# A change to a kernel

A Trainium2 kernel in raw Bass. Each change is traced through the code before it is run; then its result is given, and at the end why.

## The inputs

The reference program's inputs, by name, type and shape:

~~~text
x: float32 [8, 512, 512]
itok_B_0_15: int32 [8]
itok_B_34_63: int32 [8]
fside_Bx16xSxS_0: float32 [8, 16, 512, 512]
itok_B_0_7: int32 [8]
condB_dt: float32 [8]
mask_Bx1xSxS_bk0: bool [8, 1, 512, 512]
L0_cond_down_W: float32 [128, 512]
L0_cond_down_b: float32 [128]
L0_cond_up_W: float32 [512, 128]
L0_cond_up_b: float32 [512]
L0_cond_expert_W: float32 [16, 128, 128]
L0_cond_expert_b: float32 [16, 128]
L0_cond_domain_emb: float32 [16, 128]
L0_cond_ln_gamma: float32 [512]
L0_cond_ln_beta: float32 [512]
L1_cond_W_ada: float32 [512, 1024]
L1_cond_b_ada: float32 [1024]
L1_cond_Wq: float32 [512, 512]
L1_cond_bq: float32 [512]
L1_cond_Wk: float32 [512, 512]
L1_cond_bk: float32 [512]
L1_cond_Wv: float32 [512, 512]
L1_cond_bv: float32 [512]
L1_cond_Wo: float32 [512, 512]
L1_cond_bo: float32 [512]
L1_cond_W1: float32 [512, 2048]
L1_cond_b1: float32 [2048]
L1_cond_W2: float32 [2048, 512]
L1_cond_b2: float32 [512]
L1_cond_g2: float32 [512]
L1_cond_beta2: float32 [512]
L2_cond_Wi: float32 [8, 512, 2048]
L2_cond_bi: float32 [8, 2048]
L2_cond_Wo: float32 [8, 2048, 512]
L2_cond_bo: float32 [8, 512]
L2_cond_gamma: float32 [8, 512]
L2_cond_beta: float32 [8, 512]
L3_cond_A_grid: float32 [2, 512, 512]
L3_cond_B_grid: float32 [3, 512, 512]
~~~

## The kernel

This version passes the check below. Parts that the changes do not touch are left out, as marked.

~~~python
import math
from contextlib import ExitStack
import numpy as np
import concourse.bass as bass
from concourse import mybir
ALU = mybir.AluOpType
ACT = mybir.ActivationFunctionType
F32 = mybir.dt.float32
F16 = mybir.dt.float16
BF16 = mybir.dt.bfloat16
I32 = mybir.dt.int32
U8 = mybir.dt.uint8
LINKS_A = 18
LINKS_B = 134
P = 128
B, S, D = 8, 512, 512
T = S // P
C = D // P
NE0, A = 16, 128
H, HD = 16, 32
G = H // 4
FF = 2048
NF = FF // P
NE2 = 8
WS = 256.0
# ... lines 26 to 30 left out
    def __init__(self, order, unsignalled=(), preceding=None):
        self.uses = [0] * 8
        self.place = {}
        last = {bank: key for key, bank in preceding or order}
        self.first, seen = {}, set()
        for key, bank in order:
# ... lines 37 to 52 left out
HT = H * T
NQ = G * T
SLOTS_ALL = NQ + 4
# ... lines 56 to 66 stand in the diff
DVE_L0 = {5: (("stats0", 0), ("stats0", 1)), 6: (("stats0", 2), ("stats0", 3)),
          10: (("stats1", 0), ("stats1", 1)), 11: (("stats1", 2), ("stats1", 3))}
POOL_L0 = {2: (("up_bias",),), 9: (("rstd", 0),), 10: (("gain0", 0), ("gain0", 1)), 11: (("gain0", 2), ("gain0", 3)),
           14: (("rstd", 1),)}
OF_THIS = ("q", "k", "v", "R")
def attention_slots(final):
    order, ring = [], 0
    for u in range(SLOTS_ALL):
        if u < NQ:
            order += [(("S", u, i), i) for i in range(4)]
        for v, kb in pv_parts(u):
            if v % 2 == 0 and kb == 0:
                order.append((("ctx", v // 2), 7))
        keys = [("T", u - 2, 3)] if 1 < u <= NQ + 1 else []
        keys += [key for key in BESIDE.get(u, []) if not final or key[0] in OF_THIS] + ([("T", u - 1, i) for i in range(3)] if 0 < u <= NQ else [])
        for key in keys:
            order.append((key, 4 + ring % 3))
# ... lines 84 to 89 stand in the diff
    w2 = [(a["W2"][k * P:(k + 2) * P, :].rearrange("(k p) n -> p k n", p=P), k) for k in range(0, NF, 2)]
    return w1[:C] + w2[:2] + w1[C:C + 2] + w2[2:3] + w1[C + 2:] + w2[3:]
def staged(stage, late, i, at):
    v = stage[:, i, :] if i < C else late[:, i - C, :] if i < NS else stage[:, i - NS + 2, :]
    return v if isinstance(at, tuple) else v.rearrange("p (k n) -> p k n", k=2)
def staged_in(stage_in, i):
# ... lines 96 to 102 left out
def attention_order(final):
    order = [(("q", 0), 4), (("k", 0), 5), (("v", 0), 6), (("v", 1), 7)]
# ... lines 105 to 107 left out
def is_final(it):
    return isinstance(it, int)
def attention_pass(nc, a, ada_rows, x2_dram, sh):
    stage, late, stage_in, cols, cols_in = sh["stage"], sh["late"], sh["stage_in"], sh["cols"], sh["cols_in"]
    x1T, x1T_split, w_hi, w_split, x2_out = sh["hT"], sh["hT_split"], sh["w_hi"], sh["w_split"], sh["x2_out"]
    banks = Banks(attention_order(False), ("ctx",))
    banks_final = Banks(attention_order(True), ("ctx",), attention_order(False))
    with ExitStack() as ctx:
        def sb(name, shape, dt):
            return ctx.enter_context(nc.sbuf_tensor(name, shape, dt))
        def sem(name):
            return ctx.enter_context(nc.semaphore(name))
# ... lines 120 to 123 left out
        ident = sb("ident", [P, P], F32)
# ... lines 125 to 140 left out
        xT = [sb(f"xT_{h}", [P, C, S], F16) for h in ("hi", "lo")]
# ... lines 142 to 149 left out
        tiles = sh["w1_words"][:, 0:4 * NR, :]
# ... lines 151 to 158 left out
        hT = [ctx32[:, h * D // 2:(h + 1) * D // 2].bitcast(F16) for h in range(2)]
# ... lines 160 to 174 left out
        mv = sb("mv", [P, T, 2], F32)
        var = sb("var", [P, T], F32)
# ... lines 177 to 183 stand in the diff
        vec_later_in = sem("vec_later_in")
        dom_in = sem("dom_in")
# ... lines 186 to 213 left out
        g_split = sem("g_split")
# ... lines 215 to 236 left out
        carrier = sem("wait_carrier")
# ... lines 238 to 255 left out
        def claim(pe, it, key):
            bank, _, last = place(it, key)
            signal, per, k = read_by(last)
            if last[0] == "S":
                k += last[1] * T
            if last[0] == "T":
                k += last[1] * T // 2
            first = (banks_final if is_final(it) else banks).first[key]
            pe.wait_ge(signal, base.get(signal, 0) + it * per + (0 if first else k + 1))
            return psum[bank]
        def arrived(eng, it, key):
            bank, before, _ = place(it, key)
            eng.wait_ge(full[bank], it * banks.uses[bank] + before + 1)
            return psum[bank]
        def full_of(it, key):
            return full[place(it, key)[0]]
        def beside(it, u):
            return [key for key in BESIDE.get(u, []) if not is_final(it) or key[0] in OF_THIS]
        FIRST = [("xT", c) for c in range(C)] + [("down",), ("expert",)] + [("up", t) for t in range(T)]
        FIRST += [("x1T", c) for c in range(C)]
        FIRST_BANK = {key: i if i < 6 else i - 6 for i, key in enumerate(FIRST)}
# ... lines 277 to 407 left out
                l0_tile(pool, it, ("xT", C - 1))
# ... lines 409 to 453 left out
        def _(pe):
            begin(pe, "tensor")
            pe.wait_ge(ident_set, 3)
            def three(out, w, x, first, last):
                pe.matmul(out, w[0], x[0], start=first, stop=False)
                pe.matmul(out, w[0], x[1], start=False, stop=False)
                return pe.matmul(out, w[1], x[0], start=False, stop=last)
# ... lines 461 to 517 left out
            def sequence(it):
# ... lines 519 to 562 left out
                def values(v, kb):
# ... lines 564 to 571 left out
                    for i in range(4):
                        h = 4 * g + i
                        mm = pe.matmul(psum[7][HD * i:HD * i + HD, cols], v32[:, kb, h * HD:(h + 1) * HD],
# ... lines 575 to 577 left out
                def turn(u, i):
                    pe.wait_ge(prob_ready, 1 + it * HT + 4 * u + i + 1)
                    bank = claim(pe, it, ("T", u, i))
                    for t in range(T):
                        mm = pe.transpose(bank[:, t * P:(t + 1) * P], tiles[:, 4 * (u % NR) + i, t * P:(t + 1) * P],
                                          ident[:, :])
                    mm.then_inc(full_of(it, ("T", u, i)), 1)
                def out_products(c):
# ... lines 586 to 588 left out
                    for t in range(T):
                        if c == 0:
                            claim(pe, it, ("wo", t))
                        mm = three(psum[t][:, :], [x[:, c, t * P:(t + 1) * P] for x in xT],
# ... lines 593 to 618 left out
                        turn(u - 1, 2)
                for c in range(C):
# ... lines 621 to 626 stand in the diff
        @block.scalar
        def _(act):
            begin(act, "scalar")
            def l0_part(it, key):
                q = before_it(it)
                if key[0] == "xT":
                    bank = l0_tile(act, it, key)
                    act.activation(xT[0][:, key[1], :], bank[:, :], ACT.Copy).then_inc(x_hi, 1)
                if key[0] == "x1T":
                    bank = l0_tile(act, it, key)
                    act.activation(x1T[0][:, key[1], :], bank[:, :], ACT.Copy).then_inc(x1_hi, 1)
# ... lines 638 to 641 left out
                if key[0] == "expert":
                    act.wait_ge(expert_ready, q + 1)
                    act.wait_ge(g_split, q + 1)
# ... lines 645 to 678 left out
            def sequence(it):
                def take(key):
# ... lines 681 to 688 left out
                    elif name == "R":
# ... lines 690 to 693 left out
                        act.activation(rinv_T[:, :], bank[:, :], ACT.Copy).then_inc(rinv_T_ready, 1)
# ... lines 695 to 699 left out
                def context_hi(g):
                    act.wait_ge(ctx_ready, 1 + it * G + g + 1)
                    act.activation(xT[0][:, g, :], ctx32[:, :], ACT.Identity, bias=bv[:, g:g + 1]).then_inc(ctx_hi, 1)
                def evacuate(u, i):
                    bank = arrived(act, it, ("T", u, i))
                    act.wait_ge(pv_done, 1 + it * (NQ // 2) + max(0, u // 2 - 1))
                    act.activation(pT[:, (u // 2) % 2, i, :, (u % 2) * P:(u % 2 + 1) * P],
                                   bank[:, :].rearrange("p (t q) -> p t q", t=T), ACT.Copy).then_inc(pT_ready[1], 1)
                for u in range(SLOTS_ALL):
# ... lines 709 to 716 stand in the diff
                            h, j = 4 * (u // T) + i, u % T
                            act.wait_ge(scored, 1 + it * HT + 4 * u + i + 1)
# ... lines 719 to 807 left out
                    bank = l0_tile(dve, it, ("up", i))
# ... lines 809 to 954 left out
                        dve.scalar_tensor_tensor(out=sh["w1"][1][:, i, 0:2 * D], in0=stage[:, i, :], scalar=WS,
                                                 in1=sh["w1"][0][:, i, 0:2 * D], op0=ALU.mult, op1=ALU.subtract).then_inc(w_split, 1)
# ... lines 957 to 965 left out
STEPS = 2 * NF
LAG_DOWN = 2
NW = 6
# ... lines 969 to 972 left out
CHUNK = {k: (4 + 2 * k if k < NW else NF + k - 3) for k in range(NF)}
LAST_POOL = 3 + 14
KEPT = 4
NORM2 = 2 * NF - 9
def ffn_pass(nc, a, x2_dram, out, sh):
    stage, late, stage_in, cols, cols_in = sh["stage"], sh["late"], sh["stage_in"], sh["cols"], sh["cols_in"]
    w1, xT, w_hi, w_split = sh["w1"], sh["hT"], sh["w_hi"], sh["w_split"]
    order, ring = [], 0
    def in_ring(key):
        nonlocal ring
        order.append((key, 4 + ring % 4))
# ... lines 984 to 997 stand in the diff
            return ctx.enter_context(nc.sbuf_tensor(name, shape, dt))
        def sem(name):
            return ctx.enter_context(nc.semaphore(name))
        w2 = [sb(f"w2_{h}", [P, NF, D], F16) for h in ("hi", "lo")]
        wl = [sb(f"wl_{h}", [P, NW, 2 * D], F16) for h in ("hi", "lo")]
        raw = stage[:, 0:2, :]
        prod = stage[:, 2:4, :].rearrange("p n (h d) -> p (n h) d", h=2)
        tmp, outt = (stage[:, i, :].rearrange("p (h d) -> p h d", h=2) for i in (4, 5))
        x2_first = stage[:, C:C + 2, :].rearrange("p n (h d) -> p (n h) d", h=2)
        ident = sb("ident2", [P, P], F32)
        dmat = sb("dmat", [P, 10, P], F16)
        bi = sb("bi", [P, NF], F32)
        g2, beta2, b2, b1, dt, idx = (cols[n] for n in ("g2", "beta2", "b2", "b1", "dt", "idx"))
# ... lines 1011 to 1016 stand in the diff
        grid = sb("grid", [P, 3, D], F32)
        halo_w = sb("halo_w", [8, P], F16)
        halo = sb("halo", [8, T, D], F16)
        vsp, msp = ([late[:, i + j, :].bitcast(F16).rearrange("p (t d) -> p t d", t=T) for j in range(2)] for i in (4, 6))
        edge = sb("edge", [P, 4], F32)
        last_grid = [w.rearrange("p c f -> p (c f)").bitcast(F32).rearrange("p (h t d) -> p h t d", h=2, t=T)[:, half, :, :]
                     for w in (w1[0][:, :, :], w1[1][:, :, :]) for half in range(2)] + [prod[:, :, :]]
        last_prod = [w[:, :, :].rearrange("p k d -> p (k d)").bitcast(F32) for w in w2]
        last_ghost = sb("last_ghost", [P, 6], F32)
        half_id, minus_half_id, minus_id = (x2[:, 0, i * P:(i + 1) * P] for i in range(3))
        stats = sb("stats2", [P, T, 6], F32)
        mv = sb("mv2", [P, T, 2], F32)
# ... lines 1029 to 1041 stand in the diff
        chunk_hi = sem("chunk_hi")
        chunk_split = sem("chunk_split")
# ... lines 1044 to 1051 stand in the diff
        acc_full = sem("acc_full")
        x3_ready = sem("x3_ready")
        x3b_ready = sem("x3b_ready")
        r_ready = sem("r_ready")
        x2b_ready = sem("x2b_ready")
        h2_ready = sem("h2_ready")
# ... lines 1058 to 1063 left out
        y_done = sem("y_part_done")
# ... lines 1065 to 1079 left out
        carrier = sem("ffn_wait_carrier")
# ... lines 1081 to 1084 left out
        def begin(eng, name):
            for s in BEGUN[name]:
                eng.sem_inc(s, 1)
        def is_last(it):
            return isinstance(it, int) and it == B - 1
        def is_first(it):
            return isinstance(it, int) and it == 0
# ... lines 1092 to 1098 stand in the diff
                    pe.wait_ge(signal, base[signal] + (it - 1) * per + k + 1)
                elif not is_first(it):
                    pe.wait_ge(signal, base[signal] + (it - 1) * per)
            elif not is_first(it) or not banks.first[key] or signal in base:
                pe.wait_ge(signal, base.get(signal, 0) + it * per + (0 if banks.first[key] else k + 1))
            return psum[bank]
        def arrived(eng, it, key):
            bank, before, _ = banks.place[key]
            eng.wait_ge(full[bank], it * banks.uses[bank] + before + 1)
            return psum[bank]
        def full_of(key):
            return full[banks.place[key][0]]
        def downs(n):
            return n + 1 - n // NF
        PIECES, PIECE_OF_ROW = [], {}
# ... lines 1114 to 1120 left out
        HALF_OF_W1 = 1 + max(i for i, (_, at) in enumerate(weight_pieces(a)) if isinstance(at, tuple))
# ... lines 1122 to 1138 left out
        def _(sp):
            for i in range(NS, len(PIECES)):
# ... lines 1141 to 1144 left out
                signal, _ = staged_in(stage_in, i)
                sp.dma_start(PIECES[i][1], PIECES[i][0]).then_inc(signal, 16)
            sp.dma_start(dmat[:, :, :], a["dmat"]).then_inc(dmat_in, 16)
            sp.dma_start(halo_w[:, :], a["halo"]).then_inc(dmat_in, 16)
            sp.wait_ge(idx_clipped, 1)
            def sequence(it):
                e = sp.value_load(idx[0:1, 0:1] if is_first(it) else idx[0:1, bass.ds(it, 1)], min_val=0, max_val=NE2 - 1)
                def load_chunk(k):
                    sp.wait_ge(chunk_split, 1 + it * NF + max(0, k - 1))
# ... lines 1154 to 1159 left out
                def load_next_x2():
                    sp.wait_ge(x2b_ready, it * T + T)
                    if is_first(it):
                        sp.wait_ge(w_split, C + 2)
                    nxt = (it + 1) % B
# ... lines 1165 to 1175 stand in the diff
                if not is_first(it):
                    loads += [(ALPHA[t - 1] if t else -1, 1, stencil_load, (sp, it - 1, "alpha", t)) for t in range(T)]
                    loads += [(BETA[t - 1] if t else ALPHA[-1], 1, stencil_load, (sp, it - 1, "beta", t)) for t in range(T)]
# ... lines 1179 to 1189 stand in the diff
        def alpha_products(pool, it, t):
            pool.wait_ge(f_ready, it * T + t + 1)
# ... lines 1192 to 1198 left out
        def beta_products(pool, it, t):
            pool.wait_ge(beta_in, (it * T + t + 1) * 32)
            pool.wait_ge(alpha_done, it * T + T)
            pool.wait_ge(y_done, 1 + it * T + t)
# ... lines 1203 to 1205 left out
            pool.tensor_tensor(prod[:, 2, :], prod[:, 1, :], prod[:, 0, :], ALU.subtract).then_inc(beta_prod, 1)
            pool.tensor_tensor(prod[:, 3, :], prod[:, 1, :], prod[:, 0, :], ALU.add).then_inc(beta_prod, 1)
        def move_x2(pool, src, t):
            pool.tensor_tensor(x2[:, t, :], src[:, t, :], b2[:, :], ALU.add).then_inc(x2b_ready, 1)
        @block.gpsimd
        def _(pool):
            begin(pool, "gpsimd")
            pool.memset(ident[:, :], 0.0).then_inc(ident_set, 1)
# ... lines 1214 to 1220 stand in the diff
            for t in range(T):
# ... lines 1222 to 1232 stand in the diff
                for t in range(0 if is_last(it) else T):
                    pool.wait_ge(r_ready, 1 + it * T + t + 1)
# ... lines 1235 to 1240 left out
            for dst, k in ((half_id, 0.5), (minus_half_id, -0.5), (minus_id, -1.0)):
                pool.tensor_scalar(dst, ident[:, :], k, None, ALU.mult).then_inc(last_pool, 1)
# ... lines 1243 to 1252 left out
        def stencil(pe, bank, t, rows_beside, begins=True):
# ... lines 1254 to 1261 left out
            for i, (w, x) in enumerate(terms):
                mm = pe.matmul(bank[:, :], w, x, start=begins and i == 0, stop=(i == len(terms) - 1))
# ... lines 1264 to 1270 left out
        def _(pe):
            def three(out, w, x, first, last):
# ... lines 1273 to 1301 stand in the diff
                        pe.wait_ge(w_split, PIECE_OF_ROW[n] + 1)
                    pe.wait_ge(g_split, 1 + it * STEPS + n + 1)
                    w = [x[:, k, :] for x in w2] if n < NF else [x[:, k % NW, D:2 * D] for x in wl]
                    for t in range(T):
                        if n == 0 and t == 0:
                            pe.wait_ge(r_ready, 1 + it * T)
                        mm = three(psum[t][:, :], [x[:, n % 4, t * P:(t + 1) * P] for x in gT], w, k == 0, k == NF - 1)
                        if k == NF - 1:
# ... lines 1310 to 1322 stand in the diff
                        pe.sem_inc(full_of(("L3", t)), 1)
                        return
# ... lines 1325 to 1328 left out
                    stencil(pe, bank, t, True).then_inc(full_of(("L3", t)), 1)
                for half in range(2):
                    if half:
# ... lines 1332 to 1361 stand in the diff
            sequence(B - 1)
            def last_stencil(t, rows, ends):
# ... lines 1364 to 1368 left out
                for i, (w, x) in enumerate(terms):
                    mm = pe.matmul(psum[t][:, :], w, x, start=False, stop=ends and i == len(terms) - 1)
                if ends:
                    mm.then_inc(full[t], 1)
            pe.wait_ge(last_pool, 3)
            for t in range(T):
# ... lines 1375 to 1379 left out
                for i, (w, x) in enumerate(terms):
                    mm = pe.matmul(psum[t][:, :], w, x, start=i == 0, stop=False)
# ... lines 1382 to 1392 left out
        def alpha_hi(act, it, t):
            act.wait_ge(alpha_prod, it * 12 + 3 * t + 3)
            act.activation(msp[0][:, t, :], prod[:, 1, :], ACT.Copy).then_inc(grid_hi, 1)
            act.wait_ge(v_ready, it * T + t + 1)
            act.activation(vsp[0][:, t, :], tmp[:, 0, :], ACT.Copy).then_inc(grid_hi, 1)
        @block.scalar
        def _(act):
            begin(act, "scalar")
            def piece_hi(i):
                _, src, hi, _ = PIECES[i]
                act.wait_ge(*staged_in(stage_in, i))
                act.activation(hi, src, ACT.Copy, scale=WS).then_inc(w_hi, 1)
# ... lines 1405 to 1417 stand in the diff
                    func, vec = (ACT.Gelu_apprx_sigmoid, b1) if n < NF else (ACT.Gelu, bi)
                    act.activation(g32[:, n % 2, :], bank[:, :], func, scale=1.0 / WS,
                                   bias=vec[:, n % NF:n % NF + 1]).then_inc(gelu_ready, 1)
                    if is_first(it):
                        if n == 1:
                            act.wait_ge(sh["x2_out"], 1 + B * 64)
                        for i in PIECE_AT.get(n, ()):
                            piece_hi(i)
                    for k in range(NF):
                        if CHUNK[k] == n:
                            act.wait_ge(chunk_in[k % 2], (it * (NF // 2) + k // 2 + 1) * 16)
                            if k >= NW:
                                act.wait_ge(down_done, it * (STEPS - 2) + downs(NF + k - NW))
                            act.activation(wl[0][:, k % NW, :], raw[:, k % 2, :], ACT.Copy, scale=WS)\
                                .then_inc(chunk_hi, 1)
                    if n in ALPHA and not is_first(it):
# ... lines 1434 to 1441 stand in the diff
            sequence(B - 1)
            for t in range(T + 2):
                if t < T:
                    act.wait_ge(last_m2_ready, t + 1)
                    act.activation(msp[0][:, t, :], last_views(t)[1][0], ACT.Copy).then_inc(last_m2_hi, 1)
                    act.wait_ge(last_w_ready, t + 1)
                    act.activation(vsp[0][:, t, :], tmp[:, 0, :], ACT.Copy).then_inc(last_w_hi, 1)
# ... lines 1449 to 1453 left out
        def _(dve):
# ... lines 1455 to 1526 left out
            def total(it, row, t):
                s = tmp[:, 0, :]
                r = it - 1
                dve.wait_ge(y_done, 1 + r * T + t + 1)
# ... lines 1531 to 1538 left out
            dve.wait_ge(cols_in, 16 * len(cols))
            dve.tensor_scalar(idx[:, :], idx[:, :], 0, NE2 - 1, ALU.max, ALU.min).then_inc(idx_clipped, 1)
            def piece_lo(i):
                _, src, hi, lo = PIECES[i]
                dve.wait_ge(w_hi, i + 1)
# ... lines 1544 to 1562 stand in the diff
                    if n >= 4 and (n - 4) % NF != NF - 1:
                        dve.wait_ge(down_done, it * (STEPS - 2) + downs(n - 4))
                    link(dve.tensor_copy(gT[0][:, n % 4, :], g32[:, n % 2, :]))
                    dve.tensor_tensor(gT[1][:, n % 4, :], g32[:, n % 2, :], gT[0][:, n % 4, :], ALU.subtract)\
                        .then_inc(g_split, 1)
                    if is_first(it):
                        for i in PIECE_AT.get(n, ()):
                            piece_lo(i)
                    for k in range(NF):
                        if CHUNK[k] == n:
                            dve.wait_ge(chunk_hi, it * NF + k + 1)
                            dve.scalar_tensor_tensor(out=wl[1][:, k % NW, :], in0=raw[:, k % 2, :], scalar=WS,
                                                     in1=wl[0][:, k % NW, :], op0=ALU.mult, op1=ALU.subtract)\
                                .then_inc(chunk_split, 1)
# ... lines 1577 to 1583 left out
                    if is_last(it):
                        continue
                    if n == NORM2:
                        dve.wait_ge(x2_in, it * 16 + 16)
                        norm_stats(link, x2n, range(T))
                    if n == NORM2 + 1:
# ... lines 1590 to 1599 stand in the diff
            def residual(it, t):
                dve.wait_ge(acc_full, it * 2 * T + T + t + 1)
                dve.wait_ge(x3b_ready, it * T + t + 1)
                dve.scalar_tensor_tensor(out=f[:, t, :], in0=psum[t][:, :], scalar=1.0 / WS, in1=x2[:, t, :],
# ... lines 1604 to 1628 left out
            def last_products(t):
# ... lines 1630 to 1674 left out
                dve.tensor_tensor(vsp[1][:, t, :], w, vsp[0][:, t, :], ALU.subtract).then_inc(last_split, 1)
            for t in range(T + 2):
                if t < T:
                    last_products(t)
                if t == 0:
                    last_stats((2, 3))
                if t >= 2:
                    dve.wait_ge(full[t - 2], B + 1)
                    dve.wait_ge(out_ready, 1 + (B - 1) * T + t - 2)
                    dve.scalar_tensor_tensor(out=tmp[:, 1, :], in0=psum[t - 2][:, :], scalar=dt[:, B - 1:B],
                                             in1=f[:, t - 2, :], op0=ALU.mult, op1=ALU.add).then_inc(step_ready, 1)
def four_layers(nc, a, out):
    ada_rows = nc.dram_tensor("ada_rows", (B, 2 * D), F32).ap()
    x2 = nc.dram_tensor("x2_rows", (B, S, D), F32).ap()
    with ExitStack() as ctx:
        stage = ctx.enter_context(nc.sbuf_tensor("stage", [P, 6, 2 * D], F32))
        late = ctx.enter_context(nc.sbuf_tensor("late", [P, 8, 2 * D], F32))
        shapes = [(n, [P, D], F32) for n in ("g2", "beta2", "b2")] + [("b1", [P, NF], F32), ("dt", [P, B], F32), ("idx", [1, B], I32)]
        cols = {n: ctx.enter_context(nc.sbuf_tensor(n, shape, dtype)) for n, shape, dtype in shapes}
        stage_in = [ctx.enter_context(nc.semaphore(f"stage{i}_in")) for i in range(NS + 1)]
        w1_words = ctx.enter_context(nc.sbuf_tensor("w1_words", [P, 16, D], F32))
# ... lines 1696 to 1703 stand in the diff
def stencil_blocks():
    d1, d2 = np.zeros((S, S)), np.zeros((S, S))
    for i in range(1, S - 1):
# ... lines 1707 to 1720 left out
def laid_out(inputs):
    w = {n: np.ascontiguousarray(np.asarray(v)) for n, v in inputs.items()}
    col = lambda v: v.reshape(-1, P).T
    half = D // 2
# ... lines 1725 to 1757 left out
~~~

## The check

Each version is built for the chip and then run in the instruction-level simulator with its race detector on. The run must end, and the outputs must be finite and agree with the reference within bounds. A version can fail by a data race, a semaphore race, a deadlock, NaN or inf, wrong values, a read of memory that it has not written, or a refusal by the build. The simulator fills memory that was never written with NaN and refuses most reads of bytes that still belong to an earlier tile.

## Change 1, to the kernel above

~~~diff
--- before.py
+++ after.py
@@ -56,11 +56,11 @@
 NR = 3
 def pv_parts(u):
     return [(v, kb) for v in range(NQ // 2) for kb in range(T) if 2 * v + 3 + kb // 2 == u]
-BESIDE = {0: [("v", 2), ("xT", 0), ("xT", 1)], 1: [("v", 3), ("xT", 2), ("xT", 3)],
+BESIDE = {0: [("xT", 0), ("xT", 1), ("v", 2)], 1: [("xT", 2), ("xT", 3), ("v", 3)],
           2: [("down",), ("q", 1)], 3: [("expert",), ("k", 1)], 4: [("up", 0), ("up", 1)],
           5: [("R", 0), ("up", 2), ("up", 3)], 6: [("q", 2)], 7: [("k", 2)], 9: [("R", 1)], 10: [("q", 3)],
           11: [("k", 3)], 13: [("R", 2)], 17: [("R", 3)]}
-ACT_AFTER = {0: 3, 1: 3, 2: 3, 3: 2, 5: 0, 6: 3, 9: 0, 10: 3, 13: 0, 17: 0}
+ACT_AFTER = {0: 2, 1: 2, 2: 3, 3: 2, 5: 0, 6: 3, 9: 0, 10: 3, 13: 0, 17: 0}
 DVE_AFTER = {4: 2, 5: 2}
 ACT_L0 = {8: (("scale0", 0), ("scale0", 1)), 9: (("scale0", 2), ("scale0", 3)),
           13: (("scale1", 0),), 14: (("scale1", 1),), 16: (("scale1", 2), ("scale1", 3))}
@@ -84,6 +84,7 @@
             ring += 1
     return order
 NS = 12
+AHEAD = 2
 PIECE_AT = {0: (4, 5), **{n: (n + 5,) for n in range(1, 11)}}
 def weight_pieces(a):
     w1 = [(a["W1"][c * P:(c + 1) * P, half * 1024:(half + 1) * 1024], (c, half)) for half in range(2) for c in range(C)]
@@ -177,7 +178,7 @@
         rstd = sb("rstd", [P, T], F32)
         shift = sb("shift", [P, T], F32)
         newt = sb("newt", [P, T], F32)
-        psum = [ctx.enter_context(nc.psum_tensor(f"bank{i}", [P, S], F32)) for i in range(8)]
+        psum = sh["psum"]
         full = [sem(f"bank{i}_full") for i in range(8)]
         raw_in = [sem(f"raw{i}_in") for i in range(6)]
         vec_in = sem("vec_in")
@@ -621,6 +622,15 @@
                     l0_products(it, ("x1T", c))
                 out_products(2)
                 out_products(3)
+                if is_final(it):
+                    for n in range(AHEAD):
+                        for c in range(C):
+                            if n == 0:
+                                pe.wait_ge(x1T_split, (it + 2) * C)
+                                pe.wait_ge(w_split, c + 1)
+                            mm = three(psum[4 + n][:, :], [w[:, c, n * P:(n + 1) * P] for w in sh["w1"]],
+                                       [x[:, c, :] for x in x1T], c == 0, c == C - 1)
+                        mm.then_inc(sh["ups_ahead"], 1)
             with pe.Fori(0, B - 1) as it:
                 sequence(it)
             sequence(B - 1)
@@ -709,8 +719,8 @@
                     if 1 < u <= NQ + 1:
                         evacuate(u - 2, 3)
                     for i in range(5):
-                        if i == ACT_AFTER.get(u, 4):
-                            for key in beside(it, u):
+                        for key in beside(it, u):
+                            if i == (3 if key[0] == "v" else ACT_AFTER.get(u, 4)):
                                 take(key)
                         if i < 4 and u < NQ:
                             tile = tiles[:, 4 * (u % NR) + i, :]
@@ -984,14 +994,12 @@
         ring += 1
     for n in range(STEPS):
         if n == NF:
-            order += [(("x3T", c), c) for c in range(C)]
+            order.append((("x3T", 0), 0))
             in_ring(("L3", 0))
             in_ring(("L3", 1))
         in_ring(("up", n))
         if n in STENCIL:
             in_ring(("L3", STENCIL[n]))
-    for c in range(C):
-        in_ring(("h2T", c))
     banks = Banks(order)
     with ExitStack() as ctx:
         def sb(name, shape, dt):
@@ -1011,6 +1019,8 @@
         l2_rows = sb("l2_rows", [P, 3, D], F32)
         x2n, x2 = (late[:, i:i + 2, :].rearrange("p n (h d) -> p (n h) d", h=2) for i in (0, 2))
         h2 = sb("h2", [P, T, D], F32)
+        x3_halves = h2[:, :, :].rearrange("p t d -> p (t d)").bitcast(F16).rearrange("p (h t d) -> p h t d", h=2, t=T)
+        h2_halves = [stage[:, 2 + i, :].bitcast(F16).rearrange("p (t d) -> p t d", t=T) for i in range(2)]
         f = sb("f", [P, T, D], F32)
         g32 = sb("g32", [P, 2, S], F32)
         gT = [sb(f"g2T_{h}", [P, 4, S], F16) for h in ("hi", "lo")]
@@ -1029,13 +1039,12 @@
         var = sb("var2", [P, T], F32)
         rstd = sb("rstd2", [P, T], F32)
         newt = sb("newt2", [P, T], F32)
-        psum = [ctx.enter_context(nc.psum_tensor(f"ffn_bank{i}", [P, S], F32)) for i in range(8)]
+        psum = sh["psum"]
         full = [sem(f"ffn_bank{i}_full") for i in range(8)]
         idx_clipped = sem("idx_clipped")
         dmat_in = sem("dmat_in")
         halo_in = sem("halo_in")
         ident_set = sem("ffn_ident_set")
-        zeroed = sem("zeroed")
         x2_in = sem("x2_in")
         rows_in = sem("rows_in")
         chunk_in = [sem(f"chunk{i}_in") for i in range(2)]
@@ -1044,8 +1053,8 @@
         alpha_in = sem("alpha_grids_in")
         beta_in = sem("beta_grids_in")
         hi_done = sem("ffn_hi_done")
-        h2T_split = sem("h2T_split")
-        x3T_split = sem("x3T_split")
+        splits_and_zeroed = sem("splits_and_halo_zeroed")
+        transposed_in = [sem("transposed_hi_in"), sem("transposed_lo_in")]
         gelu_ready = sem("gelu_ready")
         g_split = sem("ffn_g_split")
         down_done = sem("down_done")
@@ -1092,7 +1101,7 @@
         def claim(pe, it, key):
             bank, _, last = banks.place[key]
             k = last[1]
-            signal, per = {"h2T": (h2T_split, C), "x3T": (x3T_split, C), "up": (gelu_ready, STEPS),
+            signal, per = {"x3T": (splits_and_zeroed, 2 * T), "up": (gelu_ready, STEPS),
                            "L3": (sum_ready, T)}[last[0]]
             if last[0] == "L3":
                 if not is_first(it) and not banks.first[key]:
@@ -1165,11 +1174,22 @@
                     sp.dma_start(x2n[:, :, :], x2_dram[nxt].rearrange("(t p) d -> p t d", p=P)).then_inc(x2_in, 16)
                 def load_halo():
                     sp.wait_ge(alpha_done, it * T)
-                    sp.wait_ge(zeroed, 1)
                     for k, part in enumerate((*vsp, *msp)):
                         sp.dma_start(halo[k:k + 1, 1:T, :], part[P - 1:P, 0:T - 1, :]).then_inc(halo_in, 16)
                         sp.dma_start(halo[4 + k:5 + k, 0:T - 1, :], part[0:1, 1:T, :]).then_inc(halo_in, 16)
-                loads = [(CHUNK[k - 2] if k >= 2 else -1, 0, load_chunk, (k,)) for k in range(NF)]
+                def transpose_x3():
+                    arrived(sp, it, ("up", NF - 1))
+                    sp.sem_inc(carrier, 1)
+                    for half, t in ((0, 0), (0, 1), (1, 0), (1, 1), (0, 2), (1, 2)):
+                        if half:
+                            sp.wait_ge(splits_and_zeroed, it * (2 * T) + t + 2)
+                        else:
+                            sp.wait_ge(hi_done, it * (2 * T) + t + 1)
+                        sp.sem_inc(carrier, 1)
+                        sp.dma_start(xT[half][:, :, t * P:(t + 1) * P], x3_halves[:, half, t, :], transpose=True)\
+                            .then_inc(transposed_in[half], 16)
+                loads = [(NF, -1, transpose_x3, ())]
+                loads += [(CHUNK[k - 2] if k >= 2 else -1, 0, load_chunk, (k,)) for k in range(NF)]
                 loads += [(ALPHA[1], 2, load_rows, ())]
                 if not is_last(it):
                     loads += [(ALPHA[1], 3, load_next_x2, ())]
@@ -1179,11 +1199,20 @@
                     loads += [(ALPHA[-1], 2, load_halo, ())]
                 for _, _, load, args in sorted(loads, key=lambda x: x[:2]):
                     load(*args)
+                if not is_last(it):
+                    arrived(sp, it, ("up", STEPS - 1))
+                    sp.sem_inc(carrier, 1)
+                    sp.wait_ge(splits_and_zeroed, it * (2 * T) + 2 * T + 1)
+                    sp.sem_inc(carrier, 1)
+                    for half in range(2):
+                        for t in range(T):
+                            sp.dma_start(xT[half][:, :, t * P:(t + 1) * P], h2_halves[half][:, t, :], transpose=True)\
+                                .then_inc(transposed_in[half], 16)
             sequence(0)
             with sp.Fori(1, B - 1) as it:
                 sequence(it)
             sequence(B - 1)
-            sp.wait_ge(x3T_split, B * C)
+            sp.wait_ge(splits_and_zeroed, 1 + (B - 1) * 2 * T + T)
             sp.wait_ge(sum_ready, 1 + (B - 1) * T)
             for g in (3, 1, 2, 4, 0):
                 sp.dma_start(last_grid[g], a["grids"][g].rearrange("(t p) d -> p t d", p=P)).then_inc(last_grid_in[g], 16)
@@ -1214,7 +1243,7 @@
             pool.wait_ge(ident_set, 1)
             pool.affine_select(out=ident[:, :], in_=ident[:, :], compare_op=ALU.not_equal, fill=1.0, base=0,
                                pattern=[[-1, P]], channel_multiplier=1).then_inc(ident_set, 1)
-            pool.memset(halo[:, :, :].rearrange("p t d -> p (t d)").bitcast(F32), 0.0).then_inc(zeroed, 1)
+            pool.memset(halo[:, :, :].rearrange("p t d -> p (t d)").bitcast(F32), 0.0).then_inc(splits_and_zeroed, 1)
             pool.wait_ge(cols_in, 16 * len(cols))
             pool.wait_ge(stage_in[NS], 16)
             pool.wait_ge(w_split, 2 * C)
@@ -1222,11 +1251,14 @@
                 move_x2(pool, x2_first, t)
             def sequence(it):
                 if not is_first(it):
+                    for half_in in transposed_in:
+                        pool.wait_ge(half_in, it * (2 * T - 1) * 16)
                     for t in range(T):
                         alpha_products(pool, it - 1, t)
                     for t in range(T):
                         beta_products(pool, it - 1, t)
-                arrived(pool, it, ("x3T", C - 1))
+                arrived(pool, it, ("x3T", 0))
+                pool.wait_ge(splits_and_zeroed, 1 + it * (2 * T) + T)
                 pool.wait_ge(rows_in, it * 32 + 32)
                 for t in range(T):
                     pool.tensor_tensor(x2[:, t, :], x2[:, t, :], l2_rows[:, 0, :], ALU.add).then_inc(x3b_ready, 1)
@@ -1273,29 +1305,41 @@
                 pe.matmul(out, w[0], x[0], start=first, stop=False)
                 pe.matmul(out, w[0], x[1], start=False, stop=False)
                 return pe.matmul(out, w[1], x[0], start=False, stop=last)
-            def h2_transposes(bank, c):
-                for t in range(T):
-                    mm = pe.transpose(bank[:, t * P:(t + 1) * P], h2[:, t, c * P:(c + 1) * P], ident[:, :])
-                return mm
             pe.wait_ge(sh["hT_split"], (B + 1) * C)
             def sequence(it):
                 def up(n):
+                    if is_first(it) and n < AHEAD:
+                        pe.wait_ge(sh["ups_ahead"], n + 1)
+                        pe.sem_inc(full_of(("up", n)), 1)
+                        return
                     bank = claim(pe, it, ("up", n))
                     k = n % NF
-                    if is_first(it) and n in (0, NF // 2):
-                        pe.wait_ge(w_split, C if n == 0 else HALF_OF_W1)
+                    if is_first(it) and n == NF // 2:
+                        pe.wait_ge(w_split, HALF_OF_W1)
                     if n >= NF:
                         pe.wait_ge(chunk_split, 1 + it * NF + k + 1)
                     for c in range(C):
-                        if n % NF == 0:
-                            if n:
-                                pe.wait_ge(x3T_split, it * C + c + 1)
-                            elif not is_first(it):
-                                pe.wait_ge(h2T_split, it * C)
                         w = [x[:, c, k * P:(k + 1) * P] for x in w1] if n < NF else \
                             [x[:, k % NW, c * P:(c + 1) * P] for x in wl]
                         mm = three(bank[:, :], w, [x[:, c, :] for x in xT], c == 0, c == C - 1)
                     mm.then_inc(full_of(("up", n)), 1)
+                def first_ups(half):
+                    ws = [[[x[:, n, c * P:(c + 1) * P] for x in wl] if half else [x[:, c, n * P:(n + 1) * P] for x in w1]
+                           for c in range(C)] for n in range(2)]
+                    first = [claim(pe, it, ("up", half * NF + n)) for n in range(2)]
+                    if half:
+                        pe.wait_ge(chunk_split, 1 + it * NF + 2)
+                        pe.wait_ge(splits_and_zeroed, 1 + it * (2 * T) + T)
+                    pe.wait_ge(transposed_in[0], (it * (2 * T - 1) + half * (T - 1)) * 16)
+                    for n in range(2):
+                        for c in range(C):
+                            pe.matmul(first[n][:, :], ws[n][c][0], xT[0][:, c, :], start=c == 0, stop=False)
+                            pe.matmul(first[n][:, :], ws[n][c][1], xT[0][:, c, :], start=False, stop=False)
+                    pe.wait_ge(transposed_in[1], (it * (2 * T - 1) + half * (T - 1)) * 16)
+                    for n in range(2):
+                        for c in range(C):
+                            mm = pe.matmul(first[n][:, :], ws[n][c][0], xT[1][:, c, :], start=False, stop=c == C - 1)
+                        mm.then_inc(full_of(("up", half * NF + n)), 1)
                 def down(n):
                     k = n % NF
                     if is_first(it) and n in PIECE_OF_ROW:
@@ -1310,13 +1354,21 @@
                             mm.then_inc(acc_full, 1)
                     if k < NF - 1:
                         mm.then_inc(down_done, 1)
-                def down_tile(t, ks):
+                def down_tile(half, t, ks):
                     for k in ks:
-                        pe.wait_ge(g_split, 1 + it * STEPS + NF + k + 1)
-                        mm = three(psum[t][:, :], [x[:, k % 4, t * P:(t + 1) * P] for x in gT],
-                                   [x[:, k % NW, D:2 * D] for x in wl], False, k == NF - 1)
+                        pe.wait_ge(g_split, 1 + it * STEPS + half * NF + k + 1)
+                        if is_first(it) and half * NF + k in PIECE_OF_ROW:
+                            pe.wait_ge(w_split, PIECE_OF_ROW[half * NF + k] + 1)
+                        w = [x[:, k % NW, D:2 * D] for x in wl] if half else [x[:, k, :] for x in w2]
+                        mm = three(psum[t][:, :], [x[:, k % 4, t * P:(t + 1) * P] for x in gT], w, False, k == NF - 1)
                         if k == NF - 1:
                             mm.then_inc(acc_full, 1)
+                        elif t == T - 1 and not half:
+                            mm.then_inc(down_done, 1)
+                def last_downs(half):
+                    lasts = range(NF - KEPT, NF - 1)
+                    for t, ks in ((0, lasts), (1, lasts), (0, (NF - 1,)), (1, (NF - 1,)), (2, (*lasts, NF - 1)), (3, (*lasts, NF - 1))):
+                        down_tile(half, t, ks)
                 def run_stencil(t):
                     bank = claim(pe, it, ("L3", t))
                     if is_first(it):
@@ -1332,30 +1384,25 @@
                         if is_first(it):
                             pe.wait_ge(ident_set, 2)
                         run_stencil(0)
-                        for t in range(T):
-                            pe.wait_ge(x3_ready, it * T + T)
-                            for c in range(C):
-                                mm = pe.transpose(psum[c][:, t * P:(t + 1) * P], x2[:, t, c * P:(c + 1) * P], ident[:, :])
-                                if t == T - 1:
-                                    mm.then_inc(full_of(("x3T", c)), 1)
+                        pe.wait_ge(x3_ready, it * T + T)
+                        for c in range(C):
+                            mm = pe.transpose(psum[0][:, c * P:(c + 1) * P], x2[:, T - 1, c * P:(c + 1) * P], ident[:, :])
+                        mm.then_inc(full_of(("x3T", 0)), 1)
                         run_stencil(1)
                     for n in range(half * NF, half * NF + NF):
-                        up(n)
-                        if n - LAG_DOWN >= half * NF and not (is_last(it) and n - LAG_DOWN >= STEPS - KEPT):
+                        if n == NF or n == 0 and not is_first(it):
+                            first_ups(half)
+                        if n % NF > 1 or n < NF and is_first(it):
+                            up(n)
+                        if half * NF <= n - LAG_DOWN < half * NF + NF - KEPT:
                             down(n - LAG_DOWN)
                         if n in STENCIL:
                             run_stencil(STENCIL[n])
-                    if half and is_last(it):
-                        lasts = range(NF - KEPT, NF - 1)
-                        for t, ks in ((0, lasts), (1, lasts), (0, (NF - 1,)), (1, (NF - 1,)), (2, (*lasts, NF - 1)), (3, (*lasts, NF - 1))):
-                            down_tile(t, ks)
-                        return
-                    if half:
-                        pe.wait_ge(h2_ready, it * T + T)
-                        for c in range(C):
-                            h2_transposes(claim(pe, it, ("h2T", c)), c).then_inc(full_of(("h2T", c)), 1)
-                    for n in range(half * NF + NF - LAG_DOWN, half * NF + NF):
-                        down(n)
+                    if half == 0 or is_last(it):
+                        last_downs(half)
+                    else:
+                        for n in range(STEPS - KEPT, STEPS):
+                            down(n)
             sequence(0)
             with pe.Fori(1, B - 1) as it:
                 sequence(it)
@@ -1405,13 +1452,14 @@
             act.wait_ge(cols_in, 16 * len(cols))
             def sequence(it):
                 prev = it - 1
-                def copy_hi(key, c):
-                    bank = arrived(act, it, key)
-                    act.activation(xT[0][:, c, :], bank[:, :], ACT.Copy).then_inc(hi_done, 1)
                 for n in range(STEPS):
                     if n == NF:
-                        for c in range(C):
-                            copy_hi(("x3T", c), c)
+                        for t in range(T - 1):
+                            act.wait_ge(x3_ready, it * T + t + 1)
+                            act.activation(x3_halves[:, 0, t, :], x2[:, t, :], ACT.Copy).then_inc(hi_done, 1)
+                        bank = arrived(act, it, ("x3T", 0))
+                        act.activation(xT[0][:, :, (T - 1) * P:], bank[:, :].rearrange("p (c q) -> p c q", c=C), ACT.Copy)\
+                            .then_inc(hi_done, 1)
                         act.wait_ge(rows_in, it * 32 + 32)
                     bank = arrived(act, it, ("up", n))
                     act.wait_ge(g_split, 1 + it * STEPS + max(0, n - 1))
@@ -1434,8 +1482,14 @@
                         alpha_hi(act, prev, ALPHA.index(n))
                     if n in SUM and not is_first(it):
                         relu_store(act, prev, prev, SUM.index(n))
-                for c in range(0 if is_last(it) else C):
-                    copy_hi(("h2T", c), c)
+                    if n in (NORM2 + 3, NORM2 + 4) and not is_last(it):
+                        if n == NORM2 + 3:
+                            act.wait_ge(y_done, 1 + it * T)
+                            if is_first(it):
+                                act.wait_ge(w_split, len(PIECES))
+                        for t in range(2 * (n - NORM2 - 3), 2 * (n - NORM2 - 2)):
+                            act.wait_ge(h2_ready, it * T + t + 1)
+                            act.activation(h2_halves[0][:, t, :], h2[:, t, :], ACT.Copy).then_inc(hi_done, 1)
             sequence(0)
             with act.Fori(1, B - 1) as it:
                 sequence(it)
@@ -1544,19 +1598,28 @@
                 dve.scalar_tensor_tensor(out=lo, in0=src, scalar=WS, in1=hi, op0=ALU.mult, op1=ALU.subtract).then_inc(w_split, 1)
             def sequence(it, link):
                 prev = it - 1
-                def lo_of(key, k, c, signal):
-                    dve.wait_ge(hi_done, it * 2 * C + k + 1)
-                    dve.tensor_tensor(xT[1][:, c, :], psum[banks.place[key][0]][:, :], xT[0][:, c, :], ALU.subtract)\
-                        .then_inc(signal, 1)
+                def x3_of(t):
+                    dve.wait_ge(acc_full, it * (2 * T) + t + 1)
+                    dve.wait_ge(x2b_ready, it * T + t + 1)
+                    dve.scalar_tensor_tensor(out=x2[:, t, :], in0=psum[t][:, :], scalar=1.0 / WS,
+                                             in1=x2[:, t, :], op0=ALU.mult, op1=ALU.add).then_inc(x3_ready, 1)
+                def x3_lo(t):
+                    dve.wait_ge(x3_ready, it * T + t + 1)
+                    dve.wait_ge(hi_done, it * (2 * T) + t + 1)
+                    dve.tensor_tensor(x3_halves[:, 1, t, :], x2[:, t, :], x3_halves[:, 0, t, :], ALU.subtract)\
+                        .then_inc(splits_and_zeroed, 1)
                 for n in range(STEPS):
                     if n == NF:
-                        for t in range(T):
-                            dve.wait_ge(acc_full, it * 2 * T + t + 1)
-                            dve.wait_ge(x2b_ready, it * T + t + 1)
-                            dve.scalar_tensor_tensor(out=x2[:, t, :], in0=psum[t][:, :], scalar=1.0 / WS,
-                                                     in1=x2[:, t, :], op0=ALU.mult, op1=ALU.add).then_inc(x3_ready, 1)
-                        for c in range(C):
-                            lo_of(("x3T", c), c, c, x3T_split)
+                        x3_of(0)
+                        x3_of(1)
+                        x3_lo(0)
+                        x3_lo(1)
+                        x3_of(2)
+                        x3_lo(2)
+                        x3_of(3)
+                        dve.wait_ge(hi_done, it * (2 * T) + T)
+                        dve.tensor_tensor(xT[1][:, :, (T - 1) * P:], psum[0][:, :].rearrange("p (c q) -> p c q", c=C),
+                                          xT[0][:, :, (T - 1) * P:], ALU.subtract).then_inc(splits_and_zeroed, 1)
                     if n in SUM and not is_first(it):
                         total(it, dt[:, bass.ds(prev, 1)], SUM.index(n))
                     dve.wait_ge(gelu_ready, 1 + it * STEPS + n + 1)
@@ -1590,10 +1653,14 @@
                         norm_rstd(link, 1e-5)
                     if n in (NORM2 + 2, NORM2 + 3):
                         norm_scale(link, h2, x2n, g2[:, :], beta2[:, :], range(2 * (n - NORM2 - 2), 2 * (n - NORM2 - 1)), h2_ready)
+                    if n in (NORM2 + 4, NORM2 + 5):
+                        for t in range(2 * (n - NORM2 - 4), 2 * (n - NORM2 - 3)):
+                            dve.wait_ge(hi_done, it * (2 * T) + T + t + 1)
+                            dve.wait_ge(h2_ready, it * T + t + 1)
+                            dve.tensor_tensor(h2_halves[1][:, t, :], h2[:, t, :], h2_halves[0][:, t, :], ALU.subtract)\
+                                .then_inc(splits_and_zeroed, 1)
                 if is_last(it):
                     return
-                for c in range(C):
-                    lo_of(("h2T", c), C + c, c, h2T_split)
                 for t in range(T):
                     residual(it, t)
                 dve.wait_ge(r_ready, 1 + it * T + T)
@@ -1696,8 +1763,9 @@
         w1 = [w1_words[:, 8 * i:8 * i + 8, :].rearrange("p n d -> p (n d)").bitcast(F16).rearrange("p (c f) -> p c f", c=C)
               for i in range(2)]
         hT = [ctx.enter_context(nc.sbuf_tensor(f"hT_{h}", [P, C, S], F16)) for h in ("hi", "lo")]
-        sh = {"stage": stage, "late": late, "cols": cols, "w1_words": w1_words, "w1": w1, "hT": hT, "stage_in": stage_in}
-        for n in ("cols_in", "hT_split", "w_hi", "w_split", "x2_out"):
+        psum = [ctx.enter_context(nc.psum_tensor(f"bank{i}", [P, S], F32)) for i in range(8)]
+        sh = {"psum": psum, "stage": stage, "late": late, "cols": cols, "w1_words": w1_words, "w1": w1, "hT": hT, "stage_in": stage_in}
+        for n in ("cols_in", "hT_split", "w_hi", "w_split", "x2_out", "ups_ahead"):
             sh[n] = ctx.enter_context(nc.semaphore(n))
         attention_pass(nc, a, ada_rows, x2, sh)
         ffn_pass(nc, a, x2, out, sh)
~~~

### Trace

1. Hunks in diff order.
 - BESIDE/ACT_AFTER: xT before v at u=0,1, so ring banks 4..6 are reassigned. AHEAD=2 is added.
 - Attention psum, FFN psum and `four_layers`: one shared set of 8 banks, plus new semaphore `ups_ahead`.
 - Attention PE tail: `three(psum[4 + n]...)` for n=0,1.
 - ACT: the take loop is split by key.
 - FFN order: x3T shrinks from banks 0..3 to bank 0; h2T is dropped.
 - `x3_halves` aliases h2; `h2_halves` aliases stage slots 2,3.
 - Semaphores: `zeroed`, `h2T_split`, `x3T_split` become `splits_and_zeroed`; `transposed_in[2]` is new.
 - SP: DMA transposes of x3 tiles 0..2 and of h2. Pool: new waits.
 - PE: `first_ups`, `down_tile(half, ...)`, `last_downs`. ACT and DVE: new hi/lo splits.

2. BESIDE. At u=0 the ring gives xT0→4, xT1→5, v2→6. `claim` derives the bank's predecessor from the same order, so it moves with the list. ACT takes xT at i=2 and v at i=3, which keeps list order. The PE emission lines are left out. No printed line conflicts.

3. Are banks 4,5 free for the ups ahead? PE waits `x1T_split, (it + 2) * C` = 36 at it=7, the same value as `hT_split (B + 1) * C`. FIRST_BANK puts the first x1T tiles in banks 4..7; the final order's lines are left out. The earlier T tiles were evacuated before the products that feed `out_products`. Weights: `w_split, c + 1` covers rows c of W1's first half, and columns n*128 for n<2 lie inside it. FFN ring entries 0 and 1 map to banks 4 and 5, matching `psum[4 + n]`. PE relays `ups_ahead` n+1 into `full_of(("up", n))`, so ACT sees it.

4. Counts of `splits_and_zeroed`: the memset gives 1; each trip but the last adds three x3_lo, one for the last x3 tile, and four h2, so 2T=8. x3 tile t needs 1+8it+t+1 = 8it+t+2, as SP waits. Could DVE increments stand in for the memset's? DVE first waits `x2b_ready`, which Pool raises after the memset in its queue, so the order holds. After the final trip the value is 1+56+4=61; SP waits for 1+7*8+4=61.

5. `hi_done`: 3+1 for x3 and 4 for h2 give 8 per trip but the last; the DVE waits `it*8+t+1` and `it*8+4+t+1` match. `transposed_in`: 3 then 4 make 7 per half on each trip but the last. Half 0 waits it*7*16, half 1 (it*7+3)*16, Pool it*7*16. All match.

6. Aliasing. x3_halves holds 2*4*512 F16, exactly h2's 8192 bytes per partition. Could norm_scale at n=25 overwrite a half being transposed? DVE is there only after gelu 25, hence after up(16), for which PE waited on both transposes. h2_halves occupies prod; ACT waits `y_done, 1 + it * T` and, on trip 0, `w_split, len(PIECES)`. Pool's next prod write waits for the transposes. The lines producing y_done and the values of SUM are left out.

7. xT overwrite: SP waits `arrived(sp, it, ("up", NF - 1))`, or up 31 for h2. TensorE's matmuls complete in program order, so earlier ups have finished reading xT. All transposes come from SP, a single stream; the Trainium skill's DMA page warns only of two transposing streams. Source and destination are 2-byte, destination in SBUF, 128 partitions.

8. gT slots. Half 0 issues down(0..11) in the loop, down(11) after up(13). DVE n=15 needs down 11, so there is no cycle. At n=16 it needs 13 downs; `last_downs(0)` raises three more with t=3, for 15 in that half. Half 1 adds 15, totalling STEPS-2=30. On half 1, n=31 needs down 27, issued after up(29).

9. SP order: transpose_x3 sorts at (16,-1), after chunk 7 (position CHUNK[5]=14) and before chunk 8 (position 19). ACT waits on rows_in only after all hi copies the transposes need, so no cycle is printed.

10. Which waits used the removed x3T increments on banks 1..3? The old order placed `("x3T", c)` in bank c, and PE did `mm.then_inc(full_of(("x3T", c)), 1)` at t==T-1. Thus full[0..3] each rose once per trip, 8 by the end. `down` raises acc_full and down_done, not full. Now only `full_of(("x3T", 0))` = full[0] rises.

11. At the end, `last_stencil` does `if ends: mm.then_inc(full[t], 1)`. DVE, in the unchanged tail, waits `dve.wait_ge(full[t - 2], B + 1)` = 9 for t=2..5. Before: 8+1=9 on each of full[0..3]. After: full[0] = 8+1 = 9 passes at t=2; full[1] at t=3 reaches 0+1 = 1.

12. Could something else raise full[1..3]? In the new order bank 0 holds only x3T, and every other key goes through `in_ring`, banks 4..7. Every printed `full_of` of `ffn_pass` names up, L3 or x3T. The hidden tail lines are unchanged, and the old total of 9 already accounts for all increments from hidden code: 8 by x3T and one by last_stencil. So full[1] falls short by 8.

13. Consequence: DVE stops at t=3 before step_ready for tile 1, and later output work that needs it cannot finish. This happens on every schedule. Nothing printed earlier fails: claims on up and L3 keep their banks, since the four h2T entries that were removed stood last in the order.

14. Forecast: the nine-count wait on full[1], left stale when x3T shrank to bank 0, is certain to hang. Possible trouble around hidden SUM or y_done lines is only conjecture and ranks below it. Expected: deadlock in the last grid step.

Verdict before the run: it deadlocks (chance of passing: 4 in 100).

### Result

The version deadlocked.

~~~text
DeadlockException: Deadlock detected!
simulate(): machine quiescent with 5 timeline(s) still parked — deadlock:
  The program has branches, so an instruction said to be still to come may never run.
  Core 0: DVE is stuck at I-12501 (EventSemaphore, just before kernel.py:1751): ffn_bank1_full (Sem196) is 1 and must be >= 9. Everything found on this core that adds to it has run; PE I-9818 (Matmult, kernel.py:1417) is the last in program order.
  Core 0: ACT is stuck at I-10646 (EventSemaphore, just before kernel.py:1437): step_ready (Sem236) is 29 and must be >= 30. DVE I-12502 (TensorScalarPtr, kernel.py:1751) would add 1, but comes 1 instruction after I-12501, where DVE is stuck; 2 more instructions would add to it.
  Core 0: PE is stuck at I-12517 (EventSemaphore, just after kernel.py:1417): barrier_Pool_Activation_PE_DVE_SP_release (Sem97) is 0 and must be >= 1. PL I-12524 (EventSemaphore) would add 4, but comes 1 instruction after I-12523, where PL is stuck.
  Core 0: PL is stuck at I-12523 (EventSemaphore, just after kernel.py:49): barrier_Pool_Activation_PE_DVE_SP_gather (Sem96) is 2 and must be >= 4. ACT I-12514 (Drain, just after kernel.py:1439) would add 1, but comes 11 instructions after I-10646, where ACT is stuck; 1 more instruction would add to it.
  Core 0: SP is stuck at I-12521 (EventSemaphore, just after kernel.py:1218): barrier_Pool_Activation_PE_DVE_SP_release (Sem97) is 0 and must be >= 1. PL I-12524 (EventSemaphore) would add 4, but comes 1 instruction after I-12523, where PL is stuck.
~~~

## Trying a fix

Steps 10 to 12 found it: `ffn_bank1_full` is `full[1]`, at 1 where `B + 1` is 9; ACT's `step_ready` 29 of 30 is tile 1. The wait must count each bank's own uses: `B * banks.uses[t - 2] + 1`, hence 9, 1, 1, 1.

~~~diff
--- before.py
+++ after.py
@@ -1747,5 +1747,5 @@
                     last_stats((2, 3))
                 if t >= 2:
-                    dve.wait_ge(full[t - 2], B + 1)
+                    dve.wait_ge(full[t - 2], B * banks.uses[t - 2] + 1)
                     dve.wait_ge(out_ready, 1 + (B - 1) * T + t - 2)
                     dve.scalar_tensor_tensor(out=tmp[:, 1, :], in0=psum[t - 2][:, :], scalar=dt[:, B - 1:B],
~~~

Bank 0 has one use per trip and banks 1 to 3 have none, so the closing increments of `last_stencil` bring the four counts to exactly 9, 1, 1 and 1, and no wait passes early. No instruction, tile or semaphore is added. The remaining risk is a fault that the deadlock hid in the last three tiles, or wrong values from the transposed halves. The run had reached the last grid step, so passing is likely. Chance of passing: 90 in 100.

The patched version passed the check.

The pass confirms that the tail wait was the only fault the check could find. The patch cures it: each wait again asks for its own bank's exact total, with no added order and nothing given up. That `banks.uses` counts keys per trip is printed in `arrived`, though the lines that fill it are left out. No hunk of the change was tested alone, and the patched version was not run on a chip.

## Why change 1 failed

The deciding rule is that a wait for more than the sum of all increments never passes; it follows from the code and the message. Before the change the four x3T increments per trip, one per bank, made a single literal right for all four banks. A chip would hang too (not run); the Trainium skill, in Debugging Trainium Hangs, lists unsatisfiable semaphore waits as a cause.

The trace in hindsight. The forecast before the run was right, and steps 10 to 12 decided it.

Step 8's count is false, without effect. Step 8 says "Half 1 adds 15"; on the last trip it adds 12, because `elif t == T - 1 and not half` raises nothing for half 1. The largest wait there, downs(27)=27, is still met by 15+12. Step 7's "warns only of two transposing streams" is too wide, also without effect: the Trainium skill's DMA page also warns of a DMA transpose beside remote writes between cores, and no printed line makes any.

Steps 2, 3 and 6 rested partly on left-out lines (PE emission, the final order, SUM and y_done). The passing run of the patched version, with only the wait changed, settles those doubts for the simulator. It also bears out step 12's inference about hidden increments, as does the message.

To carry over. When a change moves or removes keys that raise a per-bank semaphore, recount the total each bank now receives against every absolute wait on it, including waits in unchanged tail code after the loop.
